# A change to a kernel

A Trainium2 kernel in raw Bass. Each change is traced through the code before it is run; then its result is given, and at the end why.

## The inputs

From the reference program:

~~~python
kernel_name = 'mk_macaron_d2_jaxref_r8_c91a48'
~~~

The reference program's inputs, by name, type and shape:

~~~text
L0_attn_x: float32 [2, 1024, 256]
L0_attn_w_qkv: float32 [6144, 256]
L0_attn_w_out: float32 [256, 2048]
L0_ffn_w_gate_up: float32 [2048, 256]
L0_ffn_w_proj: float32 [256, 1024]
L1_attn_W_Q: float32 [256, 256]
L1_attn_W_K: float32 [256, 256]
L1_attn_W_V: float32 [256, 256]
L1_ffn_gate_w: float32 [8, 256]
L1_ffn_gate_b: float32 [8]
L1_ffn_W1: float32 [8, 128, 256]
L1_ffn_W2: float32 [8, 256, 128]
L1_ffn_W3: float32 [8, 128, 256]
L1_ffn_Ws1: float32 [128, 256]
L1_ffn_Ws2: float32 [256, 128]
L1_ffn_Ws3: float32 [128, 256]
~~~

## The kernel

This version passes the check below. Parts that the changes do not touch are left out, as marked.

~~~python
import math
from collections import namedtuple
import numpy as np
import concourse.bass as bass
from concourse import mybir
from concourse.alu_op_type import AluOpType as ALU
B, S, D = 2, 1024, 256
P = 128
TT = S // P
DC = D // P
HALF = 512
NHALF = S // HALF
TPH = HALF // P
HEADS, HD = 16, 128
PAIRS = HEADS // 2
# ... lines 16 to 18 left out
NE, EI = 8, 128
NX = NE + 1
# ... lines 21 to 26 left out
GAMMA, SCALE_BASE = 0.96875, 64
# ... lines 28 to 40 left out
    scale = (vec[None, :] ** (t / f(SCALE_BASE))[:, None]).astype(f)
# ... lines 42 to 45 left out
    xpos = np.stack([x.T for x in (cos * scale, sin * scale, cos * down, sin * down)], 1).astype(f).copy()
    diff = np.arange(S)[None, :] - np.arange(P)[:, None]
    decay = np.where(diff >= 0, GAMMA ** np.maximum(diff, 0).astype(np.float64), 0.0).astype(f)
# ... lines 49 to 61 left out
        self.sem, self.stages, self.per_pair, self.per_head, self.first = sem, stages, per_pair, per_head, first
# ... lines 63 to 69 left out
    def before(self, b, stage):
        return sum(B * count for count, _ in self.stages[:stage]) + b * self.stages[stage][0]
    def in_pair(self, p, i):
        return self.first + p * self.per_pair + i
    def in_head(self, n, i):
        return n * self.per_head + i
def build_program(nc, x, w_qkv, w_out, w_gu, w_proj, W_Q, W_K, W_V, gate_w, gate_b, W1, W2, W3, Ws1, Ws2, Ws3,
                  t_rope, t_xpos, t_decay, t_small, t_ident, t_ones, t_tiles, t_ranks, out):
    f32, f32r, bf16, fp16 = mybir.dt.float32, mybir.dt.float32r, mybir.dt.bfloat16, mybir.dt.float16
    i32 = mybir.dt.int32
    ACT = mybir.ActivationFunctionType
    AX = mybir.AxisListType.X
    base = -(-nc.sbuf_base // 32) * 32
    place = {"at": base}
    size_of = {f32: 4, f32r: 4, i32: 4, bf16: 2, fp16: 2}
    def sb(name, shape, dt):
        n = size_of[dt]
        for s in shape[1:]:
            n *= s
        t = nc.alloc_sbuf_tensor_at(name, list(shape), dt, offset=place["at"])
        place["at"] += -(-n // 32) * 32
        return t
    SQ_PIECES = 16
    N_WEIGHTS, GATE, O_SHIFT = 5, 4, 24
    SIGN_BITS = -(1 << 31) + (1 << 15)
    ident = sb("ident", [P, P], f32)
    small = sb("small", [P, 32], f32)
    X = sb("X", [P, B, TT, D], f32)
# ... lines 98 to 121 left out
    o_back = sb("o_back", [P, 1], f32)
# ... lines 123 to 131 stand in the diff
    l_inv = sb("l_inv", [P, 3], f32)
    l_back = sb("l_back", [P, 3], f32)
    h_back = sb("h_back", [P, 1], f32)
    mo_back05 = sb("mo_back05", [P, 1], f32)
# ... lines 136 to 149 stand in the diff
    place["at"] = phase0
# ... lines 151 to 166 left out
        for part, groups, at in (("gu", NG_GU, of_gu), ("p", NG_P, of_p)):
# ... lines 168 to 192 left out
    w16_all = sb("w16", [P, NX * E_COLS], fp16)
    w16 = w16_all[:].rearrange("p (e h a d) -> p e h a d", e=NX, h=2, a=3)
    xpos = sb("xpos", [P, 4, S], f32)
    decay = sb("decay", [P, S], f32)
# ... lines 197 to 205 stand in the diff
    off = sb("off", [P, NE], f32)
    chosen = sb("chosen", [P, TT, NE], fp16)
# ... lines 208 to 211 left out
    rtab = sb("rtab", [P, 96], f32)
    top_scratch = place["at"]
    place["at"] = ones_at
    rank_w = sb("rank_w", [P, 2, P], fp16)
# ... lines 216 to 241 left out
        for i, (at, n) in enumerate(ats):
# ... lines 243 to 249 left out
    bo_h = sb("bo_h", [P, 2, HALF], f32)
# ... lines 251 to 256 left out
    MT = 4
    bT_hi = sb("bT_hi", [P, MT, HALF], fp16)
    bT_lo = sb("bT_lo", [P, MT, HALF], fp16)
# ... lines 260 to 312 left out
    X_STAGES = [(TT, TT), (HEADS * TT, 2 * TT), (TT, TT), (NX * TT, NX * TT), (TT, TT), (NX * TT, NX * TT)]
# ... lines 314 to 319 left out
    UNITS = SHARED[SORTED] + SHARED[DENSE] + ROUTED[:3] + TILES + ROUTED[3:]
    NUB = len(UNITS)
# ... lines 322 to 326 left out
    COMBINE_AT = {**{17 + t: (t,) for t in range(TT - 2)}, 15 + TT: (TT - 2, TT - 1)}
# ... lines 328 to 334 stand in the diff
    LOGITS, RANKS = slice(D, D + TT * NE), slice(D + TT * NE, D + (2 * TT + 1) * NE)
# ... lines 336 to 339 left out
    def added_by(n):
        return x_added.before(0, 5) + 4 * sum(u[0] != "x" for u in UNITS[:n + 1])
# ... lines 342 to 349 stand in the diff
    def xt_set(g):
# ... lines 351 to 384 left out
    SLOTS = 2 * TT
# ... lines 386 to 457 left out
    NP = B * PAIRS
    def block_done(s, body):
        done = {11: (0, 0), 15: (1, 0), 3: (2, -1), 7: (3, -1)}.get(s)
# ... lines 461 to 466 stand in the diff
        return body != "tail"
# ... lines 468 to 471 left out
    with ctx:
        def signal(name, per_b=0, per_pair=0, stages=1, per_head=0, first=0):
            parts = [(per_b // stages, per_b // stages)] * stages if isinstance(per_b, int) else per_b
            return Signal(ctx.enter_context(nc.semaphore(name)), parts, per_pair, per_head, first)
        two_banks = [ctx.enter_context(nc.psum_tensor(f"banks{i}", [P, 2 * HALF], f32)) for i in range(4)]
        bank = [two_banks[i // 2][:, (i % 2) * HALF:(i % 2 + 1) * HALF] for i in range(8)]
        consts_in = signal("consts_in")
# ... lines 479 to 488 left out
        x_added = signal("x_added", X_STAGES, SLOTS, first=B * TT)
# ... lines 490 to 503 left out
        mo_whi, mo_wlo, mo_wT_in = signal("mo_whi"), signal("mo_wlo"), signal("mo_wT_in")
        mo_logits, router_step, router_exp = (signal(n, 2 * c, stages=2) for n, c in (("mo_logits", 1), ("router_step", 20), ("router_exp", 1)))
        rows_hi, rows_lo, rank_psum, zeroed = (signal(n) for n in ("rows_hi", "rows_lo", "rank_psum", "zeroed"))
# ... lines 507 to 517 stand in the diff
            signal(n, 4) for n in ("r_even_ready", "r_odd_ready", "r_sine_odd", "r_cosine_odd", "r_sine_even", "r_cosine_even", "r_even", "r_odd"))
# ... lines 519 to 569 left out
# ... lines 570 to 576 stand in the diff
        assert sorted(DOWNS) == sorted(UPS)
# ... lines 578 to 587 left out
        def _(sp):
# ... lines 589 to 593 left out
# ... lines 594 to 600 stand in the diff
# ... lines 601 to 614 left out
            def load_for_norm(k):
# ... lines 616 to 620 left out
                for m, w in enumerate((W_Q, W_K, W_V)):
                    sp.dma_start(moe_raw[:, k % 2, m, :], w[(k - NX) * P:(k - NX + 1) * P]).then_inc(moe_in[k % 2].sem, 16)
            def load_expert(q):
                if q >= 2:
                    sp.wait_ge(mo_wlo.sem, 2 * (q - 1))
# ... lines 626 to 631 stand in the diff
# ... lines 632 to 637 left out
            sp.dma_start(xs.rearrange("(j p) c -> p j c", p=P), zeros[:].unsqueeze(1).broadcast_to([P, SLOT_TILES, 2 * D])).then_inc(xs_zero.sem, 16)
# ... lines 639 to 658 left out
            for p in range(NP):
                n = p // B
                turns = TURNS.get(body_of(p), {})
                for z in range(SLOTS):
# ... lines 663 to 676 left out
                    if z == TURN_OUT.get(body_of(p)):
# ... lines 678 to 713 stand in the diff
# ... lines 714 to 723 left out
        def _(pool):
# ... lines 725 to 730 left out
            def ffn(f, l):
                def lo(s):
                    pool.wait_ge(h_hi_done.sem, h_hi_done.in_head(f, s + 1))
                    at = (slice(None), s // FT % NHALF, s % FT, slice(None))
                    nc.gpsimd.tensor_tensor(hT_lo[at], ff_h[:, s % 3, :], fl(hT_hi[at]), ALU.subtract).then_inc(h_lo_pool.sem, 1)
# ... lines 736 to 751 left out
                for s in range(NS):
# ... lines 753 to 758 left out
                    if (f, phase, ht) == (0, 3, 5):
                        pool.wait_ge(w_norm_made.sem, 1)
                        nc.gpsimd.tensor_tensor(w_root[:], w_norm[:], neg_half[:, 0:N_WEIGHTS], ALU.pow).then_inc(w_root_made.sem, 1)
                    if ht in POOL_LO[f][phase]:
                        lo(s)
                    if ht:
                        sum_squares(s)
                    if phase and ht == SQUARES_AFTER:
# ... lines 767 to 775 stand in the diff
# ... lines 776 to 786 left out
            def attention_pair(body, base):
# ... lines 788 to 806 left out
                for s in range(SLOTS if has_slots(body) else 3):
# ... lines 808 to 823 left out
                    if has_slots(body):
                        if s == 1 and body == "first":
# ... lines 826 to 831 stand in the diff
# ... lines 832 to 903 left out
            def expert_lo(i):
                n = width(i)
                pool.wait_ge(mo_hi_done.sem, mo_hi_done.in_head(1, i + 1))
                nc.gpsimd.tensor_tensor(bT_lo[:, i % MT, 0:n], bo_h[:, i % 2, 0:n], bT_hi[:, i % MT, 0:n], ALU.subtract).then_inc(lo_pool.sem, 1)
            def last_experts(l):
# ... lines 909 to 912 left out
# ... lines 913 to 919 stand in the diff
# ... lines 920 to 930 left out
        def _(act):
# ... lines 932 to 935 left out
            def bf16_of(i):
                nc.scalar.activation(of_part(q_w, i), of_part(raw, i), copy).then_inc(w_bf16[i].sem, 1)
            def scaled(i):
                act.wait_ge(quant_step[i].sem, 2)
                to, scale = of_part(q_scaled, i), of_part(q_scale, i)
                nc.scalar.activation(to, scale.unsqueeze(2).broadcast_to([P, scale.shape[1], GROUP]), copy).then_inc(w_scaled[i].sem, 1)
            doubled_abs(0)
            doubled_abs(1)
# ... lines 944 to 950 stand in the diff
                act.wait_ge(xT_psum.sem, xT_psum.at(b, l * LN_GROUPS + half * DC + c + 1))
                nc.scalar.activation(x16[:, b, c, half, 0, :], src, copy).then_inc(xT_hi_done.sem, 1)
# ... lines 953 to 956 left out
            nc.scalar.activation(gwT[:].rearrange("p c e -> p (c e)"), bank[0][:, 0:DC * NE], copy).then_inc(setup_copied.sem, 1)
# ... lines 958 to 984 left out
            def ffn(f, l):
# ... lines 986 to 996 left out
                for s in range(NS):
# ... lines 998 to 1012 left out
                    if f == 0 and (phase, ht) in SQ_AT:
                        weights_squared(SQ_FIRST + SQ_AT.index((phase, ht)))
                    if phase in (1, 2) and ht == 6:
# ... lines 1016 to 1030 stand in the diff
                nc.scalar.activation(aT[:, m, :, 0, :], src.rearrange("p (c o) -> p c o", c=DC), copy,
                                     scale=w_inv[:, m:m + 1]).then_inc(w_hi_done.sem, 1)
# ... lines 1033 to 1059 left out
            def attention_pair(body, base):
# ... lines 1061 to 1087 left out
                def norm_squares(k):
                    act.wait_ge(moe_in[k % 2].sem, 48 * (k // 2 + 1))
                    raw = moe_raw[:, k % 2]
                    if k < NX:
                        nc.scalar.activation(raw[:, 0:2, :], raw[:, 0:2, :], ACT.Square, accum_out=l_sq[:, 0, k:k + 1]).then_inc(l_squared.sem, 1)
                        nc.scalar.activation(raw[:, 2, :], raw[:, 2, :], ACT.Square, accum_out=l_sq[:, 1, k:k + 1]).then_inc(l_squared.sem, 1)
                    else:
                        nc.scalar.activation(raw, raw, ACT.Square, accum_out=l_sq_r[:, k - NX:k - NX + 1]).then_inc(l_squared.sem, 1)
# ... lines 1096 to 1111 left out
                for s in range(SLOTS if has_slots(body) else TAIL):
# ... lines 1113 to 1123 left out
                    if split_at(body, base, s):
                        split_hi(*split_at(body, base, s))
                    if has_slots(body):
# ... lines 1127 to 1134 stand in the diff
                def pre(sig, i):
                    return sig.in_pair(0, i)
                nc.scalar.activation(rinv[:, 0:1], ident[:, 0:1], ACT.Exp)
# ... lines 1138 to 1152 left out
                attention_pair("last", NP - 1)
                attention_pair("tail", NP)
            def expert_weights_hi(q):
                if q == 0:
# ... lines 1157 to 1166 stand in the diff
                    act.wait_ge(mo_gate.sem, mo_gate.in_head(m, i + 1))
                    if i >= 2:
                        act.wait_ge(mo_h_ready.sem, mo_h_ready.in_head(m, i - 1))
                    nc.scalar.activation(mo_s[:, i % 2, :], bank[2 * (i % 2)], ACT.Silu, scale=l_back[:, 0:1]).then_inc(mo_silu.sem, 1)
                def hi(i):
                    e, c = UPS[i]
                    act.wait_ge(mo_h_ready.sem, mo_h_ready.in_head(m, i + 1))
                    nc.scalar.activation(mT_hi[:, (q0 + e) % LAG, c, :], mo_h[:, i % 2, :], copy).then_inc(mo_hi_done.sem, 1)
# ... lines 1175 to 1177 left out
                for i in range(NU):
# ... lines 1179 to 1189 left out
                    if i == 10:
# ... lines 1191 to 1198 stand in the diff
                    ln_hi(0, l + 1, 1)
            def retention_weights_hi(part):
                act.wait_ge(ret_in.sem, 16 * 3)
                if part == 2:
                    nc.scalar.activation(r_hi[:, part], r_raw[:, part], copy, scale=l_inv[:, 2:3]).then_inc(r_hi_done.sem, 1)
                    return
                raw = r_raw[:, part].rearrange("p c (i two) -> p c i two", two=2)
                for odd in range(2):
                    nc.scalar.activation(r_hi[:, part, :, odd * P:(odd + 1) * P], raw[:, :, :, odd], copy,
                                         scale=l_inv[:, 2:3]).then_inc(r_hi_done.sem, 1)
# ... lines 1209 to 1326 left out
        def _(dve):
# ... lines 1328 to 1432 left out
            def gate_weights_split():
                nc.vector.tensor_scalar(gwT_hi[:], gwT[:], w_inv[:, GATE:GATE + 1], None, ALU.mult).then_inc(gw_split.sem, 1)
                dve.wait_ge(gw_split.sem, 1)
                nc.vector.scalar_tensor_tensor(gwT_lo[:], gwT[:], w_inv[:, GATE:GATE + 1], gwT_hi[:], ALU.mult, ALU.subtract).then_inc(gw_split.sem, 1)
            def late_norm_sums():
                dve.wait_ge(l_squared.sem, N_SQUARES)
# ... lines 1439 to 1472 stand in the diff
                dve.wait_ge(silu_done.sem, silu_done.in_head(f, s + 1))
# ... lines 1474 to 1480 left out
            def ffn(f, l):
                def lo(s):
                    dve.wait_ge(h_hi_done.sem, h_hi_done.in_head(f, s + 1))
                    at = (slice(None), s // FT % NHALF, s % FT, slice(None))
                    nc.vector.tensor_tensor(hT_lo[at], ff_h[:, s % 3, :], fl(hT_hi[at]), ALU.subtract).then_inc(h_lo_done.sem, 1)
# ... lines 1486 to 1489 left out
                def add(phase, j):
# ... lines 1491 to 1495 left out
                    nc.vector.scalar_tensor_tensor(X[:, b, t, :], src[:, 0:D], inv05[:, t:t + 1], X[:, b, t, :],
                                                   ALU.mult, ALU.add).then_inc(x_added.sem, 1)
                    ln_statistics(b, l + 1, t)
                for s in range(NS):
                    phase, ht = s // FT, s % FT
                    if (f, s) == (0, 6):
                        down_weights(0)
# ... lines 1503 to 1510 stand in the diff
                        ln_lo(0, l, 1)
# ... lines 1512 to 1538 left out
                    if phase == 3:
                        if ht == 1:
# ... lines 1541 to 1548 stand in the diff
# ... lines 1549 to 1555 left out
                    if phase in (1, 2) and ht == 1:
# ... lines 1557 to 1569 stand in the diff
# ... lines 1570 to 1572 left out
                if f == 0:
                    for i in range(3):
# ... lines 1575 to 1582 stand in the diff
                    if f == 0 and j == 1:
                        ln_normalise(1, l + 1, 0)
            def weights_lo(m, src, ready):
                dve.wait_ge(w_hi_done.sem, ready)
                nc.vector.scalar_tensor_tensor(aT[:, m, :, 1, :], src.rearrange("p (c o) -> p c o", c=DC), w_inv[:, m:m + 1],
                                               aT[:, m, :, 0, :], ALU.mult, ALU.subtract).then_inc(w_lo_done.sem, 1)
# ... lines 1589 to 1609 left out
            def attention_pair(body, base):
# ... lines 1611 to 1649 left out
                for s in range(SLOTS if has_slots(body) else TAIL):
# ... lines 1651 to 1666 left out
                    for side in SIDES[body][s - 1] if s else SIDES[body_of(base - 1)][SLOTS - 1] if has_before(body) else []:
                        if body == "first" and s in AHEAD and side == AHEAD[s]:
                            continue
# ... lines 1670 to 1675 stand in the diff
# ... lines 1676 to 1683 left out
# ... lines 1684 to 1689 stand in the diff
# ... lines 1690 to 1693 left out
            def attention():
                def pre(sig, i):
                    return sig.in_pair(0, i)
                def rope_lo(j):
                    k = PRE_QKO[j]
                    part = (slice(None), 0, k // 2, slice(k % 2 * HALF, (k % 2 + 1) * HALF))
# ... lines 1700 to 1778 left out
            def experts(m, l):
# ... lines 1780 to 1801 left out
                for i in range(NU):
# ... lines 1803 to 1824 left out
                    if m == 0 and LN_AFTER < i <= LN_AFTER + 4:
                        k = i - LN_AFTER - 1
# ... lines 1827 to 1834 stand in the diff
# ... lines 1835 to 1894 left out
            def choice_weights(b):
# ... lines 1896 to 1899 left out
                done(nc.vector.tensor_reduce(wk[:, 0], weighted1, AX, ALU.add))
                done(nc.vector.tensor_reduce(wk[:, 1], weighted2, AX, ALU.add))
            def positions(b):
# ... lines 1903 to 1909 stand in the diff
                                             bounds.unsqueeze(1).broadcast_to([P, NE, NE]), ALU.is_gt))
                done(nc.vector.tensor_reduce(nt[:], over, AX, ALU.add))
                done(nc.vector.tensor_tensor(below, nt[:].unsqueeze(1).broadcast_to([P, NE, NE]), lower, ALU.mult))
                done(nc.vector.tensor_reduce(off[:], below, AX, ALU.add))
# ... lines 1914 to 1941 left out
            def last_experts(l):
                def product(i):
                    n = width(i)
                    dve.wait_ge(mo_up.sem, mo_up.in_head(1, i + 1))
                    dve.wait_ge(mo_silu.sem, mo_silu.in_head(1, i + 1))
                    if i >= 2:
# ... lines 1948 to 1960 stand in the diff
                        return
                    for i in range(2):
                        dve.wait_ge(mo_down.sem, mo_down.in_head(1, 2 * n + i + 1))
                        for j in range(2):
                            t = half * TPH + 2 * i + j
                            weight = dw[:, t, e:e + 1] if kind == "d" else mo_back05[:]
                            nc.vector.scalar_tensor_tensor(X[:, b, t, :], bank[half_bank(2 * n + i)][:, j * D:(j + 1) * D], weight,
                                                           X[:, b, t, :], ALU.mult, ALU.add).then_inc(x_added.sem, 1)
                for i in range(NUB):
# ... lines 1970 to 1977 left out
# ... lines 1978 to 1985 stand in the diff
# ... lines 1986 to 1988 left out
                    if i == 2:
                        for c in range(DC):
# ... lines 1991 to 1997 stand in the diff
                if part == 2:
                    dve.wait_ge(r_hi_done.sem, N_RET_SPLIT)
                    nc.vector.scalar_tensor_tensor(r_lo[:, part].rearrange("p c o -> p (c o)"), r_raw[:, part].rearrange("p c o -> p (c o)"),
                                                   l_inv[:, 2:3], r_hi[:, part].rearrange("p c o -> p (c o)"), ALU.mult,
                                                   ALU.subtract).then_inc(r_lo_done.sem, 1)
# ... lines 2003 to 2119 left out
        def _(pe):
# ... lines 2121 to 2125 left out
            def transpose_part(b, l, half, c, to):
                for j in range(TPH):
# ... lines 2128 to 2130 left out
                    last = nc.tensor.transpose(to[:, j * P:(j + 1) * P], XN[:, t, c * P:(c + 1) * P], ident[:])
                last.then_inc(xT_psum.sem, 1)
# ... lines 2133 to 2139 stand in the diff
            def transposed_sum(to, groups, i):
# ... lines 2141 to 2182 left out
            def ffn(f, l):
# ... lines 2184 to 2222 left out
                for s in range(NS):
# ... lines 2224 to 2229 left out
                    if s == (4 if f else 3):
                        if f:
# ... lines 2232 to 2251 stand in the diff
                        squares(phase - 1)
# ... lines 2253 to 2376 left out
            def attention():
# ... lines 2378 to 2401 left out
                attention_pair("tail", NP)
            def experts(m, l):
                q0, x0 = m * NX, x_added.before(0, l)
                def up(i):
                    e, c = UPS[i]
                    b, half = c // NHALF, c % NHALF
                    if m == 0 and c == 0:
                        pe.wait_ge(mo_wT_in.sem, 32 * (e + 1))
                    if e == 0 and b:
                        x_ready(b, l, half)
                    if i >= 2:
                        pe.wait_ge(mo_h_ready.sem, mo_h_ready.in_head(m, i - 1))
# ... lines 2414 to 2470 left out
            def last_logits(b):
# ... lines 2472 to 2475 left out
                for t in range(TT):
                    half, rows = t // TPH, slice(t % TPH * P, (t % TPH + 1) * P)
                    for k in range(DC):
                        last = split3(bank[7][:, LOGITS][:, t * NE:(t + 1) * NE], x16[:, b, k, half, 0, rows], x16[:, b, k, half, 1, rows],
# ... lines 2480 to 2486 stand in the diff
                nc.tensor.matmul(to[:, 0:NE], earlier, of[:, 0:NE], start=True, stop=True)
# ... lines 2488 to 2692 left out
~~~

## The check

Each version is built for the chip and then run in the instruction-level simulator with its race detector on. The run must end, and the outputs must be finite and agree with the reference within bounds. A version can fail by a data race, a semaphore race, a deadlock, NaN or inf, wrong values, a read of memory that it has not written, or a refusal by the build. The simulator fills memory that was never written with NaN and refuses most reads of bytes that still belong to an earlier tile.

## Change 1, to the kernel above

~~~diff
--- before.py
+++ after.py
@@ -123,9 +123,7 @@
     l_sq = sb("l_sq", [P, 2, NX], f32)
     l_sq_r = sb("l_sq_r", [P, DC], f32)
     l_sum = sb("l_sum", [P, 3], f32)
-    l_max = sb("l_max", [3, 1], f32)
-    l_diag = sb("l_diag", [3, 3], f32)
-    l_ones = sb("l_ones", [3, P], f32)
+    l_max = sb("l_max", [P, 3], f32)
     l_norm = sb("l_norm", [P, 3], f32)
     l_root = sb("l_root", [P, 3], f32)
     l_pow = sb("l_pow", [P, 3], f32)
@@ -136,14 +134,22 @@
     rs_back = sb("rs_back", [P, 1], f32)
     moe_raw_at = place["at"]
     moe_raw = sb("moe_raw", [P, 2, 3, D], f32)
+    xn_at = place["at"]
     XN = sb("XN", [P, TT, D], f32)
     phase0 = place["at"]
+    place["at"] = xn_at
+    m16 = sb("m16", [P, 2, 2, 3, D], fp16)
+    l_all = sb("l_all", [P, P, 3], f32)
+    assert place["at"] <= phase0
+    w_rows = nc.dram_tensor("w_rows", (NX, 2, P, 3 * D), fp16, kind="Internal").ap()
+    l_rows = nc.dram_tensor("l_rows", (P, 3), f32, kind="Internal").ap()
     LAG = 4
     W_RANGE = 1024.0
     L_RANGE = 256.0
     N_NORM_LOADS = NX + DC
     N_SQUARES = 2 * NX + DC
-    N_L_SCALES = 11
+    N_L_SCALES = 10
+    N_CONSTS = 16 * 5
     ones = small[:, 0:1]
     rank = small[:, 1:1 + NE]
     neg_half = small[:, 16:16 + TT]
@@ -197,9 +203,7 @@
     r_hi = sb("r_hi", [P, 3, DC, D], fp16)
     r_lo = sb("r_lo", [P, 3, DC, D], fp16)
     scratch_at = place["at"]
-    m16 = sb("m16", [P, 2, 3, D], fp16)
     top_moe = place["at"]
-    place["at"] = scratch_at
     RO = sb("RO", [P, 8, TT, NE], f32)
     RS = [sb(f"RS{i}", [P, TT], f32) for i in range(7)]
     nt = sb("nt", [P, NE], f32)
@@ -328,7 +332,6 @@
     SCATTER_BEHIND = {0: (2,), 1: (3, 4), 2: (5, 6), 3: (7,)}
     GATHER_BEHIND = {15: (0, 1), 16: (2, 3), **{13 + t: (t,) for t in range(4, TT)}}
     TURN_BANK = [(7, 6), (7, 5)]
-    LO_BY_POOL = tuple(range(NUB))
     PICK_AFTER = 4
     ROWS_LO_AT, BEST_AFTER, SECOND_AFTER, POSITIONS_AFTER = (2, 11), 3, 8, 11
     XT_SETS = [(0,), (1, 2), (3, 4, 5)]
@@ -342,8 +345,7 @@
     def routed(b, step):
         return 2 * (N_BEST + N_WEIGHT) + b * (N_BEST + N_SECOND + N_POSITIONS + N_CHOICE) + step
     def lo_of_unit(i):
-        pooled = sum(k <= i for k in LO_BY_POOL)
-        return (lo_pool.sem, pooled) if i in LO_BY_POOL else (lo_vector.sem, i + 1 - pooled)
+        return lo_pool.sem, i + 1
     def width(i):
         kind, _, g, _ = UNITS[i]
         return GROUP_TILES[g] * P if kind == "x" else HALF
@@ -461,6 +463,18 @@
         return done if done and (body != "first" or done[1] == 0) and (body != "tail" or done[1] < 0) else None
     def pv_part(s):
         return (s - PV_LAG, 0) if s >= PV_LAG else (s - PV_LAG + SLOTS, -1)
+    NORM_PAIRS, NORM_SLOTS, SCALE_PAIR = (2, 7), (7, 9), 8
+    EXPERT_PAIRS, EXPERT_SLOTS = (9, 13), (9, 13)
+    def squares_at(p, s):
+        if NORM_PAIRS[0] <= p <= NORM_PAIRS[1] and s in NORM_SLOTS:
+            k = 2 * (p - NORM_PAIRS[0]) + NORM_SLOTS.index(s)
+            return k if k < N_NORM_LOADS else None
+        return None
+    def expert_at(p, s):
+        if EXPERT_PAIRS[0] <= p <= EXPERT_PAIRS[1] and s in EXPERT_SLOTS:
+            q = 2 * (p - EXPERT_PAIRS[0]) + EXPERT_SLOTS.index(s)
+            return q if q < NX else None
+        return None
     def body_of(p):
         return {0: "first", 1: "second", NP - 1: "last", NP: "tail"}.get(p, "odd" if p % B else "even")
     def has_slots(body):
@@ -507,11 +521,12 @@
         xs_zero, xs_in = signal("xs_zero"), signal("xs_in")
         xt_in = [signal(f"xt_in{i}") for i in range(len(XT_SETS))]
         y_copied, y_in, yg_in = signal("y_copied"), [signal(f"y_in{i}") for i in range(2)], [signal(f"yg_in{t}") for t in range(TT // 2)]
-        x_combined, lo_vector, lo_pool = signal("x_combined"), signal("lo_vector"), signal("lo_pool")
+        x_combined, lo_pool = signal("x_combined"), signal("lo_pool")
         mo_gate, mo_up, mo_silu, mo_h_ready, mo_hi_done, mo_lo_done = (
             signal(n, per_head=QUARTERS * NX) for n in ("mo_gate", "mo_up", "mo_silu", "mo_h_ready", "mo_hi_done", "mo_lo_done"))
         mo_down = signal("mo_down", per_head=2 * QUARTERS * NX)
-        l_squared, l_step, l_psum, l_rooted = (signal(n) for n in ("l_squared", "l_step", "l_psum", "l_rooted"))
+        l_squared, l_step, l_moved, l_rooted = (signal(n) for n in ("l_squared", "l_step", "l_moved", "l_rooted"))
+        w_rows_in = signal("w_rows_in")
         ret_in, tables_in = signal("ret_in"), signal("tables_in")
         r_hi_done, r_lo_done = signal("r_hi_done"), signal("r_lo_done")
         r_even_ready, r_odd_ready, r_sine_odd, r_cosine_odd, r_sine_even, r_cosine_even, r_even, r_odd = (
@@ -570,7 +585,6 @@
         LATE_DOWNS = [downs_after[i][1] for i in TWO_DOWNS]
         down_bank = [6 if n in LATE_DOWNS else 2 if n == NU - 1 else 4 for n in range(NU)]
         down_before = [max([k for k in range(n) if down_bank[k] == down_bank[n]], default=None) for n in range(NU)]
-        WEIGHTS_AFTER = {0: 2, 4: 3, 7: 4, 9: 5, 13: 6, 16: 7, 18: 8}
         LAST_OF_FIRST = down_no[NX - 1, 1]
         LN_AFTER = next(i for i in range(NU) if LAST_OF_FIRST in downs_after[i])
         assert LN_AFTER + 4 < NU
@@ -594,7 +608,6 @@
             sp.dma_start(ident[:], t_ident).then_inc(consts_in.sem, 16)
             sp.dma_start(small[:], t_small).then_inc(consts_in.sem, 16)
             sp.dma_start(ones_all[:], t_ones).then_inc(consts_in.sem, 16)
-            sp.dma_start(l_ones[:], t_ones[0:3]).then_inc(consts_in.sem, 16)
             sp.dma_start(X[:, 0], x[0].rearrange("(t p) d -> p t d", p=P)).then_inc(x_in[0].sem, 16)
             sp.dma_start(gw_raw[:], gate_w).then_inc(consts_in.sem, 16)
             sp.dma_start(gb[:], gate_b.rearrange("(a e) -> a e", a=1).broadcast_to([P, NE])).then_inc(consts_in.sem, 16)
@@ -626,6 +639,9 @@
                 else:
                     sp.wait_ge(l_squared.sem, 2 * NX + q + 1)
                 load_into(N_NORM_LOADS + q, q)
+            def store_expert(q):
+                sp.wait_ge(mo_wlo.sem, 2 * (q + 1))
+                sp.dma_start(w_rows[q].rearrange("h p c -> p h c"), m16[:, q % 2].rearrange("p h a d -> p h (a d)")).then_inc(w_rows_in.sem, 16)
             load_for_norm(0)
             load_for_norm(1)
             w_all_v = w_qkv.rearrange("(m n p) d -> m p n d", m=3, p=P)
@@ -678,36 +694,39 @@
                         turn_wo(n)
                     if p % B == 0 and z == 13 and n + 1 < PAIRS:
                         load_wo(n + 1)
-                    if p % B == 1 and p > 1 and z == 13:
-                        for k in (p - 1, p):
+                    if NORM_PAIRS[0] <= p < NORM_PAIRS[1] and z == 13:
+                        for k in (2 * (p - 1), 2 * (p - 1) + 1):
                             if k < N_NORM_LOADS:
                                 load_for_norm(k)
-                    if p == NP - 3 and z == 14:
+                    if p == NORM_PAIRS[1] and z == 15:
+                        sp.wait_ge(l_step.sem, 2)
+                        sp.dma_start(l_rows, l_sum[:]).then_inc(l_moved.sem, 16)
+                    if p == SCALE_PAIR and z == 1:
+                        sp.wait_ge(l_moved.sem, 16)
+                        sp.dma_start(l_all[:].rearrange("p r k -> p (r k)"), l_rows.rearrange("(a r) k -> a (r k)", a=1).broadcast_to([P, 3 * P])).then_inc(l_moved.sem, 16)
+                    if p == SCALE_PAIR and z == 13:
                         for q in (0, 1):
                             load_expert(q)
-            def turn_expert(e):
-                sp.wait_ge(mo_wlo.sem, 2 * (e + 1))
+                    if z in (EXPERT_SLOTS[0] + 3, EXPERT_SLOTS[1] + 2):
+                        q = expert_at(p, EXPERT_SLOTS[z != EXPERT_SLOTS[0] + 3])
+                        if q is not None:
+                            store_expert(q)
+                            if q + 2 < NX:
+                                load_expert(q + 2)
+            sp.wait_ge(x_added.sem, x_added.before(0, 2))
+            sp.wait_ge(w_rows_in.sem, 16 * NX)
+            for e in range(NX):
                 for part in range(2):
                     sp.dma_start_transpose(out=w16[:, e, part].rearrange("p a (c i) -> p (a c) i", c=DC),
-                                           in_=m16[:, part].rearrange("p a d -> p (a d)")).then_inc(mo_wT_in.sem, 16)
-            for e in range(2):
-                turn_expert(e)
-                load_expert(e + 2)
+                                           in_=w_rows[e, part]).then_inc(mo_wT_in.sem, 16)
+            for i in range(4):
+                sp.dma_start(xpos[:, i], t_xpos[:, i]).then_inc(tables_in.sem, 16)
+            sp.dma_start(decay[:], t_decay).then_inc(tables_in.sem, 16)
+            sp.dma_start(rtab[:], t_tiles).then_inc(consts_in.sem, 16)
+            sp.dma_start(rank_w[:], t_ranks).then_inc(consts_in.sem, 16)
             sp.wait_ge(x_added.sem, x_added.before(0, 3))
             for m, w in enumerate((W_Q, W_K, W_V)):
                 sp.dma_start(r_raw[:, m], w.rearrange("(c p) o -> p c o", p=P)).then_inc(ret_in.sem, 16)
-            for q in range(4, NX):
-                turn_expert(q - 2)
-                load_expert(q)
-                if q < 8:
-                    sp.dma_start(xpos[:, q - 4], t_xpos[:, q - 4]).then_inc(tables_in.sem, 16)
-                if q == 8:
-                    sp.dma_start(decay[:], t_decay).then_inc(tables_in.sem, 16)
-            for e in (NX - 2, NX - 1):
-                turn_expert(e)
-            sp.wait_ge(mo_wT_in.sem, 32 * NX)
-            sp.dma_start(rtab[:], t_tiles).then_inc(consts_in.sem, 16)
-            sp.dma_start(rank_w[:], t_ranks).then_inc(consts_in.sem, 16)
             sp.wait_ge(r_s_ready.sem, r_s_ready.at(1, len(RET_STEPS)))
             sp.wait_ge(xs_in.sem, 16 * TOPK * TT)
             for g in range(XG):
@@ -767,9 +786,6 @@
                         rsqrt_rms(phase - 1)
                     if phase == 2 and ht == 4:
                         rsqrt_ln(0, l + 1, 0)
-                    if (f, phase, ht) == (1, 1, 4):
-                        pool.wait_ge(l_step.sem, 5)
-                        nc.gpsimd.tensor_tensor(l_root[:], l_norm[:], neg_half[:, 0:3], ALU.pow).then_inc(l_rooted.sem, 1)
                 if f == 0:
                     rsqrt_ln(1, l + 1, 0)
                 rsqrt_rms(len(PHASES) - 1)
@@ -826,6 +842,9 @@
                             rope_lo(3, of)
                         for side in sides_of(s - 3) if body != "first" or s < SLOTS - 1 else []:
                             rope_lo(side.i, lambda sig, i, d=side.d: of(sig, i, d))
+                    if base == SCALE_PAIR and s == 9:
+                        pool.wait_ge(l_step.sem, 4)
+                        nc.gpsimd.tensor_tensor(l_root[:], l_norm[:], neg_half[:, 0:3], ALU.pow).then_inc(l_rooted.sem, 1)
                     if body == "last" and s == 8:
                         rsqrt_ln(0, 2, 0)
                     if body == "tail" and s == 0:
@@ -913,7 +932,7 @@
                 scatter((0,))
                 rsqrt_ln(1, l, 0)
                 scatter((1,))
-                for i in LO_BY_POOL:
+                for i in range(NUB):
                     expert_lo(i)
                     if i == 0:
                         rsqrt_ln(1, l, 1)
@@ -944,7 +963,7 @@
             scaled(0)
             bf16_of(0)
             bf16_of(1)
-            act.wait_ge(consts_in.sem, 96)
+            act.wait_ge(consts_in.sem, N_CONSTS)
             nc.scalar.activation(identb[:], ident[:], copy).then_inc(identb_made.sem, 1)
             scaled(1)
             def ln_hi_part(b, l, half, c, src):
@@ -1016,15 +1035,11 @@
                         ln_hi(1, l, phase - 1)
                     if phase == 3 and ht in (3, 7):
                         ln_hi(0, l + 1, ht // 4)
-                    if f and (phase, ht) == (3, 5):
-                        expert_weights_hi(0)
                 hi(NS - 1)
                 square(NS - 1)
                 if f == 0:
                     for i in range(3):
                         weights_hi(W_ORDER[i], bank[i], w_psum.in_head(0, i + 1))
-                else:
-                    expert_weights_hi(1)
             def weights_hi(m, src, ready):
                 act.wait_ge(w_psum.sem, ready)
                 act.wait_ge(w_scales.sem, N_SCALES)
@@ -1127,8 +1142,10 @@
                         for side in sides_of(s - 2):
                             rope_hi(side.i, of(rope_sum, side.i + 1, side.d))
                         probs_hi(s)
-                    if body == "even" and s in (7, 9) and base - 2 + (s - 7) // 2 < N_NORM_LOADS:
-                        norm_squares(base - 2 + (s - 7) // 2)
+                    if squares_at(base, s) is not None:
+                        norm_squares(squares_at(base, s))
+                    if expert_at(base, s) is not None:
+                        expert_weights_hi(expert_at(base, s))
                     if body == "tail" and s == 7:
                         silu(1, UPS_IN_TAIL - 1)
             def attention():
@@ -1157,10 +1174,10 @@
                     act.wait_ge(l_step.sem, N_L_SCALES)
                 k = N_NORM_LOADS + q
                 act.wait_ge(moe_in[k % 2].sem, 48 * (k // 2 + 1))
-                if q:
-                    act.wait_ge(mo_wT_in.sem, 32 * q)
-                nc.scalar.activation(m16[:, 0, 0:2, :], moe_raw[:, k % 2, 0:2, :], copy, scale=l_inv[:, 0:1]).then_inc(mo_whi.sem, 1)
-                nc.scalar.activation(m16[:, 0, 2, :], moe_raw[:, k % 2, 2, :], copy, scale=l_inv[:, 1:2]).then_inc(mo_whi.sem, 1)
+                if q >= 2:
+                    act.wait_ge(w_rows_in.sem, 16 * (q - 1))
+                nc.scalar.activation(m16[:, q % 2, 0, 0:2, :], moe_raw[:, k % 2, 0:2, :], copy, scale=l_inv[:, 0:1]).then_inc(mo_whi.sem, 1)
+                nc.scalar.activation(m16[:, q % 2, 0, 2, :], moe_raw[:, k % 2, 2, :], copy, scale=l_inv[:, 1:2]).then_inc(mo_whi.sem, 1)
             def experts(m, l):
                 q0 = m * NX
                 def silu(i):
@@ -1191,8 +1208,6 @@
                         router_exponential(1)
                     if m == 0 and i == NU - 2:
                         ln_hi(0, l + 1, 0)
-                    if m == 0 and i in WEIGHTS_AFTER:
-                        expert_weights_hi(WEIGHTS_AFTER[i])
                     if m == 0 and i in (14, 19, 22):
                         retention_weights_hi((14, 19, 22).index(i))
                 if m == 0:
@@ -1439,34 +1454,31 @@
                 nc.vector.tensor_reduce(l_sum[:, 0:2], l_sq[:], AX, ALU.add).then_inc(l_step.sem, 1)
                 nc.vector.tensor_tensor(l_sum[:, 2:3], l_sq_r[:, 0:1], l_sq_r[:, 1:2], ALU.add).then_inc(l_step.sem, 1)
             def late_norm_maximum():
-                dve.wait_ge(l_psum.sem, 1)
-                nc.vector.tensor_reduce(l_max[:], bank[6][0:3, 0:P], AX, ALU.max).then_inc(l_step.sem, 1)
+                dve.wait_ge(l_moved.sem, 32)
+                nc.vector.tensor_reduce(l_max[:], l_all[:].rearrange("p r k -> p k r"), AX, ALU.max).then_inc(l_step.sem, 1)
                 dve.wait_ge(l_step.sem, 3)
-                nc.vector.tensor_scalar(l_diag[:], ident[0:3, 0:3], l_max[:], None, ALU.mult).then_inc(l_step.sem, 1)
-            def late_norm_guarded():
-                dve.wait_ge(l_psum.sem, 2)
-                nc.vector.tensor_scalar(l_norm[:], bank[7][:, 0:3], 1e-30, None, ALU.max).then_inc(l_step.sem, 1)
+                nc.vector.tensor_scalar(l_norm[:], l_max[:], 1e-30, None, ALU.max).then_inc(l_step.sem, 1)
             def late_scales():
                 dve.wait_ge(l_rooted.sem, 1)
                 nc.vector.tensor_scalar(l_pow[:].bitcast(i32), l_root[:].bitcast(i32), 0x7F800000, None,
                                         ALU.bitwise_and).then_inc(l_step.sem, 1)
+                dve.wait_ge(l_step.sem, 5)
+                nc.vector.tensor_scalar(l_inv[:], l_pow[:], L_RANGE, None, ALU.mult).then_inc(l_step.sem, 1)
                 dve.wait_ge(l_step.sem, 6)
-                nc.vector.tensor_scalar(l_inv[:], l_pow[:], L_RANGE, None, ALU.mult).then_inc(l_step.sem, 1)
+                nc.vector.reciprocal(l_back[:], l_inv[:]).then_inc(l_step.sem, 1)
                 dve.wait_ge(l_step.sem, 7)
-                nc.vector.reciprocal(l_back[:], l_inv[:]).then_inc(l_step.sem, 1)
-                dve.wait_ge(l_step.sem, 8)
                 nc.vector.scalar_tensor_tensor(h_back[:], l_back[:, 0:1], 0.5 * L_RANGE, l_back[:, 0:1], ALU.mult, ALU.mult).then_inc(l_step.sem, 1)
                 nc.vector.tensor_tensor(rs_back[:], l_back[:, 2:3], l_back[:, 2:3], ALU.mult).then_inc(l_step.sem, 1)
-                dve.wait_ge(l_step.sem, 9)
+                dve.wait_ge(l_step.sem, 8)
                 nc.vector.tensor_tensor(mo_back05[:], h_back[:], l_back[:, 1:2], ALU.mult).then_inc(l_step.sem, 1)
                 dve.wait_ge(l_step.sem, N_L_SCALES)
             def expert_weights_lo(q):
                 k = N_NORM_LOADS + q
                 dve.wait_ge(mo_whi.sem, 2 * q + 1)
-                nc.vector.scalar_tensor_tensor(m16[:, 1, 0:2, :], moe_raw[:, k % 2, 0:2, :], l_inv[:, 0:1], m16[:, 0, 0:2, :], ALU.mult,
+                nc.vector.scalar_tensor_tensor(m16[:, q % 2, 1, 0:2, :], moe_raw[:, k % 2, 0:2, :], l_inv[:, 0:1], m16[:, q % 2, 0, 0:2, :], ALU.mult,
                                                ALU.subtract).then_inc(mo_wlo.sem, 1)
                 dve.wait_ge(mo_whi.sem, 2 * q + 2)
-                nc.vector.scalar_tensor_tensor(m16[:, 1, 2, :], moe_raw[:, k % 2, 2, :], l_inv[:, 1:2], m16[:, 0, 2, :],
+                nc.vector.scalar_tensor_tensor(m16[:, q % 2, 1, 2, :], moe_raw[:, k % 2, 2, :], l_inv[:, 1:2], m16[:, q % 2, 0, 2, :],
                                                ALU.mult, ALU.subtract).then_inc(mo_wlo.sem, 1)
             def product(f, s):
                 dve.wait_ge(up_ready.sem, up_ready.in_head(f, s + 1))
@@ -1503,8 +1515,6 @@
                         down_weights(2)
                     if f == 0 or s >= UPS_IN_TAIL:
                         product(f, s)
-                    if f and (phase, ht) == (1, 4):
-                        late_norm_guarded()
                     if (f, s) == (0, 0):
                         ln_normalise(0, l, 1)
                     if (f, s) == (0, 4):
@@ -1541,8 +1551,6 @@
                             ln_variance(0, l + 1, 1)
                         if ht == 3:
                             ln_lo(0, l + 1, 0)
-                        if f and ht == 6:
-                            expert_weights_lo(0)
                         if ht == 7 and f == 0:
                             ln_lo(0, l + 1, 1)
                     if f == 0 and phase == 1:
@@ -1557,13 +1565,6 @@
                         ln_variance(1, l, phase - 1)
                     if f == 0 and phase == 3 and ht == 0:
                         norm_sums()
-                    if f == 1 and phase == 0 and ht == 7:
-                        late_norm_sums()
-                    if f == 1 and phase == 1:
-                        if ht == 1:
-                            late_norm_maximum()
-                    if f == 1 and phase == 2 and ht == 2:
-                        late_scales()
                 lo(NS - 1)
                 if f == 0:
                     scales()
@@ -1575,8 +1576,6 @@
                         weights_lo(W_ORDER[i], bank[i], w_hi_done.in_head(0, i + 1))
                     gate_weights_split()
                     ln_variance(1, l + 1, 0)
-                else:
-                    expert_weights_lo(1)
                 mean_squares(len(PHASES) - 1)
                 for j in range(TPH):
                     add(len(PHASES) - 1, j)
@@ -1670,6 +1669,14 @@
                         second_part(side if s else side._replace(d=side.d - 1))
                     if s and split_at(body, base, s - 1):
                         split_lo(*split_at(body, base, s - 1))
+                    if s and expert_at(base, s - 1) is not None:
+                        expert_weights_lo(expert_at(base, s - 1))
+                    if base == NORM_PAIRS[1] and s == NORM_SLOTS[0] + 5:
+                        late_norm_sums()
+                    if base == SCALE_PAIR and s == 7:
+                        late_norm_maximum()
+                    if base == SCALE_PAIR and s == 12:
+                        late_scales()
                     if body != "tail" and block_done(s, body):
                         out_lo(*block_done(s, body))
                     if body == "first" and s in XN_TILES:
@@ -1684,6 +1691,7 @@
                     if body == "last" and s == 7:
                         ln_variance(0, 2, 0)
                     if body == "last" and s == 9:
+                        dve.wait_ge(w_rows_in.sem, 16 * NX)
                         ln_normalise(0, 2, 0)
                     if body == "tail" and s == 0:
                         ln_variance(0, 2, 1)
@@ -1827,8 +1835,6 @@
                         ln_normalise(0, l + 1, k // 2, range(2 * (k % 2), 2 * (k % 2) + 2))
                     if m == 0 and i == NU - 2:
                         ln_lo(0, l + 1, 0)
-                    if m == 0 and i in WEIGHTS_AFTER:
-                        expert_weights_lo(WEIGHTS_AFTER[i])
                     if m == 0 and i in (14, 19, 22):
                         retention_weights_lo((14, 19, 22).index(i))
                 for n in TRAILING:
@@ -1903,7 +1909,7 @@
                 done = routing_steps(b, N_BEST + N_SECOND)
                 sel2, of1, of2, score, over, below, slot, sel1 = (RO[:, i] for i in range(8))
                 bounds, lower, tile_no = rtab[:, 0:NE], rtab[:, NE:NE + NE * NE].rearrange("p (e f) -> p e f", e=NE), rtab[0:1, 72:72 + SLOT_TILES]
-                dve.wait_ge(consts_in.sem, 96 + 32)
+                dve.wait_ge(consts_in.sem, N_CONSTS + 32)
                 dve.wait_ge(rank_psum.sem, 1)
                 ranked = bank[7][:, RANKS].rearrange("p (t e) -> p t e", e=NE)
                 done(nc.vector.tensor_tensor(over, ranked[:, TT, :].unsqueeze(2).broadcast_to([P, NE, NE]),
@@ -1948,13 +1954,6 @@
                         dve.wait_ge(*lo_of_unit(i - 2))
                     nc.vector.scalar_tensor_tensor(bo_h[:, i % 2, 0:n], bank[2 * (i % 2) + 1][:, 0:n], l_pow[:, 0:1], bo_s[:, i % 2, 0:n],
                                                    ALU.mult, ALU.mult).then_inc(mo_h_ready.sem, 1)
-                def lo(i):
-                    if i in LO_BY_POOL:
-                        return
-                    n = width(i)
-                    dve.wait_ge(mo_hi_done.sem, mo_hi_done.in_head(1, i + 1))
-                    nc.vector.tensor_tensor(bT_lo[:, i % MT, 0:n], bo_h[:, i % 2, 0:n], bT_hi[:, i % MT, 0:n],
-                                            ALU.subtract).then_inc(lo_vector.sem, 1)
                 def add(n):
                     kind, b, half, e = UNITS[n]
                     if kind == "x":
@@ -1978,8 +1977,6 @@
                     if i == WEIGHTS_AT:
                         last_weights(1)
                     product(i)
-                    if i:
-                        lo(i - 1)
                     if i == 1:
                         ln_lo_part(1, l, 0, 0, bank[TURN_BANK[0][0]])
                         shifts(1, l, 1)
@@ -1991,7 +1988,6 @@
                             ln_lo_part(1, l, 1, c, bank[TURN_BANK[1][c]])
                     for t in COMBINE_AT.get(i, ()):
                         combine(t)
-                lo(NUB - 1)
                 for n in range(NUB - DOWN_LAG - 1, NUB):
                     add(n)
             def retention_weights_lo(part):
@@ -2133,7 +2129,7 @@
             def transpose_x(b, l, half, first=6):
                 for c in range(DC):
                     transpose_part(b, l, half, c, bank[first + c])
-            pe.wait_ge(consts_in.sem, 96)
+            pe.wait_ge(consts_in.sem, N_CONSTS)
             for c in range(DC):
                 last = nc.tensor.transpose(bank[0][:, c * NE:(c + 1) * NE], gw_raw[:, c * P:(c + 1) * P], ident[0:NE, 0:NE])
             last.then_inc(setup_T.sem, 1)
@@ -2232,20 +2228,12 @@
                             pe.wait_ge(x_added.sem, x_added.before(0, l))
                         transpose_x(0, l, 1)
                     if phase in (1, 2) and ht == 5:
-                        if f and phase == 1:
-                            pe.wait_ge(l_step.sem, 5)
                         transpose_x(1, l, phase - 1)
                     if phase == 3 and ht == 2:
                         transpose_x(0, l + 1, 0)
                     if phase == 3 and ht == 6:
                         x_ready(0, l + 1, 0)
                         transpose_x(0, l + 1, 1)
-                    if (f, phase, ht) == (1, 1, 0):
-                        pe.wait_ge(l_step.sem, 2)
-                        nc.tensor.transpose(bank[6][0:3, 0:P], l_sum[:], ident[:]).then_inc(l_psum.sem, 1)
-                    if (f, phase, ht) == (1, 1, 3):
-                        pe.wait_ge(l_step.sem, 4)
-                        nc.tensor.matmul(bank[7][:, 0:3], l_ones[:], l_diag[:], start=True, stop=True).then_inc(l_psum.sem, 1)
                     if phase and ht in AFTER_UP:
                         down(phase - 1, AFTER_UP[ht])
                     if phase and ht == SQUARES_AFTER:
@@ -2480,7 +2468,7 @@
                                       gwT_hi[:, k, :], gwT_lo[:, k, :], k == 0, k == DC - 1)
                 last.then_inc(mo_logits.sem, 1)
             def rank_tokens():
-                pe.wait_ge(consts_in.sem, 96 + 32)
+                pe.wait_ge(consts_in.sem, N_CONSTS + 32)
                 pe.wait_ge(router_step.sem, routed(SORTED, N_BEST + 7))
                 to, of = bank[7][:, RANKS], chosen[:].rearrange("p t e -> p (t e)")
                 earlier, every = rank_w[:, 0, :], rank_w[:, 1, :]
~~~

### Trace

1. The hunks in order, without judgement.
 - Allocations: `l_max` becomes [P,3], and `l_diag` and `l_ones` go. `m16` [P,2,2,3,D] fp16 and `l_all` [P,P,3] f32 are laid over `XN`. DRAM `w_rows` and `l_rows` are new, `N_L_SCALES` is 10, `N_CONSTS` is 80, and the old `m16` leaves the scratch area.
 - `LO_BY_POOL`, `lo_vector` and the vector `lo` go. `lo_of_unit` returns `lo_pool.sem, i + 1`.
 - `squares_at` and `expert_at` set pair and slot. `l_psum` becomes `l_moved`, and `w_rows_in` is new.
 - SP: the `l_ones` load goes. `store_expert`, the `l_rows` round trip and new load places come in. All transposes now read `w_rows` after attention, and the xpos, decay, rtab and rank_w loads move before `x_added.before(0, 3)`.
 - Pool: `l_root` moves to pair 8, slot 9.
 - ACT: the squares change pairs, and `expert_weights_hi` moves into attention. `m16` gets two buffers, guarded by `w_rows_in`.
 - DVE: late norm sums, maximum and scales plus `expert_weights_lo` move into attention, and `ln_normalise(0, 2, 0)` gains a wait for 16*NX.
 - PE: the transpose into bank 6, the matmul into bank 7 and their waits go. The constant waits use `N_CONSTS`.

2. Space of the overlay. `XN` is 8*256*4 = 8192 bytes per partition. `m16` is 2*2*3*256*2 = 6144 and `l_all` is 128*3*4 = 1536, together 7680. The assert holds, and `place["at"] = phase0` restores the allocator.

3. Is 80 the right constant count? Remaining DMAs on `consts_in` before the first wait: ident, small, ones_all, gw_raw, gb. Five times 16 is 80. The later wait of 80+32 covers rtab and rank_w. It agrees.

4. Squares. Pair 2 gives k=0,1; pair 4 gives 4,5; pair 7 gives 10, and 11 returns None. SP at z=13 loads k=2,3 in pair 2, up to k=10 in pair 6. ACT waits `48 * (k // 2 + 1)`; for k=10 that is 288, and buffer 0 has had k=0,2,4,6,8,10, six loads. Increments on `l_squared` are 18+2 = 20 = `N_SQUARES`. The guard inside `load_for_norm` is in lines left out.

5. The `l_step` chain. Sums give 1 and 2, and SP waits 2 at pair 7, z=15. The store brings `l_moved` to 16. SP waits 16, then the broadcast load brings it to 32. DVE waits 32, reduces (3), waits 3, and writes `l_norm` (4). Pool waits 4 and roots. DVE gives `l_pow` 5, waits 5, `l_inv` 6, waits 6, `l_back` 7, waits 7, `h_back` 8 and `rs_back` 9, waits 8 and `mo_back05` 10. This equals `N_L_SCALES`. On `l_moved` each DMA is fully waited for before the next is issued.

6. Is the maximum the same number? `l_all` holds row r, sum k; "p r k -> p k r" reduces over r into [P,3]. Every partition gets the maximum that the ones-times-diagonal matmul used to broadcast. The values agree.

7. Deadlock across slots? DVE pair 7 slot 12 precedes SP z=15; SP pair 8 z=1 precedes DVE slot 7; then Pool slot 9 and DVE slot 12. Nothing printed points backwards. SP's other slot waits are left out.

8. Expert loads. q=0 is k=11 in buffer 1, waiting `l_squared` 19 (k=9 squared); q=1 is k=12 in buffer 0, waiting 20. ACT waits `moe_in[1]` 288 for k=11: loads 1,3,5,7,9,11. For q≥2 `load_expert` waits `mo_wlo` 2*(q-1), which follows both reads of the raw buffer. In pair 13 only q=8 remains, and pair 9 handles q=0 and 1.

9. Reuse of `m16`. The store is `sp.wait_ge(mo_wlo.sem, 2 * (q + 1))`, then a DMA with `.then_inc(w_rows_in.sem, 16)`. ACT reuses buffer q%2 after `act.wait_ge(w_rows_in.sem, 16 * (q - 1))` for q≥2. At q=2 the wait is 16, meant as "store 0 has landed".
 Can store 1 be in flight as well? Store 0 is issued at pair 9 z=12 after `mo_wlo` 2. Store 1 is issued at z=15 after `mo_wlo` 4. Those increments come from DVE for q=1, behind ACT's q=1 writes, and the guard `if q >= 2` excludes q=1. `load_expert(2)` waits only for `mo_wlo` 2. No line waits for `w_rows_in` between the two stores.

10. Does one queue make that harmless? In the Trainium skill's "DMA: Bandwidth & Descriptors", a DMA runs on up to sixteen engines that finish separately, completion is not FIFO per issuing engine, and two DMAs in flight on one semaphore can let an intermediate wait pass before the first has landed. By the count alone, 10 increments of store 0 plus 6 of store 1 meet the 16. Unless something else orders ACT behind store 0, it then overwrites `m16[:, 0, 0]` while store 0 may still read it. By the count alone, waits at q=3 (32, with stores 1 and 2) up to q=8 have the same shape. The removed code had no such wait: transposes e+1 sat behind `mo_wlo`, behind ACT's `mo_wT_in` 32*q.

11. Transposes to PE. SP waits `w_rows_in` 144, the full total, so reading `w_rows` is sound. Then 18 transposes go out back to back, each adding 16 to `mo_wT_in`, with no wait between. PE's unchanged `pe.wait_ge(mo_wT_in.sem, 32 * (e + 1))` starts at 32 for e=0, and increments of e=1 to 8 can fill that count too. The former loop issued expert e+1 only after ACT had waited for 32*(e+1). This is a second wait of the same kind.

12. Overlay against `XN`. ACT's first `m16` write waits `l_step` 10, long after the first pair's normalised tiles were read, by way of DVE's earlier waits. The next `XN` write follows `dve.wait_ge(w_rows_in.sem, 16 * NX)`, a full total of 144, so it is closed.

13. Moved loads. xpos, decay, rtab and rank_w, and w16 for e≥2, no longer wait for stage 2 of `X_STAGES`. Whether the second ffn still uses those bytes, or `ones_all` under `rank_w`, depends on lines left out. No finding is drawn from it.

14. Removed parts. With `LO_BY_POOL` equal to all units, vector `lo` always returned at once, and `lo_of_unit` gave `lo_pool.sem, i + 1`. On PE, the wait for `l_step` 5 protected only the bank 7 value, which no longer exists. The transposes take 2-byte data from DRAM into SBUF, 768 columns to six blocks of 128, which is legal.

15. Weighing. Arithmetic, counts and space close. By the counts alone, two partial waits on shared DMA semaphores do not: `w_rows_in` at 16*(q-1), met first in pair 10, and `mo_wT_in` at 32*(e+1). Both are ambiguous by the count alone. The forecast is a semaphore race at the `w_rows_in` wait; the remaining doubt is whether the detector treats DMAs of one queue as ordered.

Verdict before the run: it fails with a semaphore race (chance of passing: 36 in 100).

### Result

The version failed with a semaphore race.

~~~text
SemaphoreRace: PE (I-20617) waits for semaphore $151 mo_wT_in >= 32, which can be met by SP (I-1566) (incremented it to 16), SP (I-1567) (incremented it to 32) and also by SP (I-1582) (incremented it to 272), SP (I-1583) (incremented it to 288): on hardware the wait may pass after either.
~~~

## Trying a fix

Step 11 found it: PE's first wait, `mo_wT_in` >= 32, counts I-1566 and I-1567, expert 0's transposes, while I-1582 and I-1583, expert 8's, are unordered against it. SP must finish each expert before the next. Steps 9 and 10's `w_rows_in` stores get the same.

~~~diff
--- before.py
+++ after.py
@@ -641,4 +641,6 @@
                 load_into(N_NORM_LOADS + q, q)
             def store_expert(q):
+                if q:
+                    sp.wait_ge(w_rows_in.sem, 16 * q)
                 sp.wait_ge(mo_wlo.sem, 2 * (q + 1))
                 sp.dma_start(w_rows[q].rearrange("h p c -> p h c"), m16[:, q % 2].rearrange("p h a d -> p h (a d)")).then_inc(w_rows_in.sem, 16)
@@ -717,4 +719,6 @@
             sp.wait_ge(w_rows_in.sem, 16 * NX)
             for e in range(NX):
+                if e:
+                    sp.wait_ge(mo_wT_in.sem, 32 * e)
                 for part in range(2):
                     sp.dma_start_transpose(out=w16[:, e, part].rearrange("p a (c i) -> p (a c) i", c=DC),
~~~

Expert e+1's increments now follow a full 32*(e+1), so none can replace those PE counts. Store q follows 16*q, which closes ACT's 16*(q-1) likewise. Both new waits concern DMAs that SP has already issued, so they add no cycle, and totals stay 288 and 144. The doubt is step 13: earlier loads may overlay bytes that the second ffn still uses in left-out lines. Chance of passing: 77 in 100.

The patched version passed the check.

The run confirms that the patched version satisfies the check; it was not run on a chip. The patch cures the `mo_wT_in` fault and keeps the change's plan. It gives up the overlap between one expert's transposes and the next, and between successive stores. A semaphore per expert, if enough were free, would keep the transposes' overlap. The message never named `w_rows_in`, so its need for the check is not shown. The hunk was added because, without it, SP does not wait for `w_rows_in` between the stores.

## Why change 1 failed

The rule is in the Trainium skill's "DMA: Bandwidth & Descriptors": DMAs in flight on one semaphore can fill an intermediate count. By that page a chip could be harmed too, since PE could read unlanded `w16`; not run.

Before the change, `turn_expert(e)` waited for `mo_wlo` at `2 * (e + 1)`, which lay behind ACT's `act.wait_ge(mo_wT_in.sem, 32 * q)`, so each expert's transposes followed the earlier total.

The trace in hindsight. The forecast before the first run was right that a semaphore race would appear, but step 15 rested it on the wrong wait first. Step 11 found the reported cause, with the right counts and the right protection in the former loop.

Step 15 is false in "a semaphore race at the `w_rows_in` wait": the message names `mo_wT_in`. The patched version orders the `w_rows_in` stores of steps 9 and 10 too.

The pass settles, for the simulator only, the overlay of step 12 and the moved loads of step 13, which step 13 left open over left-out lines. Step 4's load guard and step 7's SP slot waits also lay in left-out lines.

To carry over. When a change issues several DMAs back to back on one semaphore where each used to follow a wait for the earlier total, recheck every consumer's intermediate count: it is sound where each increment that it does not count is ordered after the wait or after the increments that it counts.
